# A change to a kernel

A Trainium2 kernel in raw Bass. Each change is traced through the code before it is run; then its result is given, and at the end why.

## The inputs

From the reference program:

~~~python
kernel_name = 'mk_seq_preln_d1_jaxref_r8_8ba3ef'
~~~

The reference program's inputs, by name, type and shape:

~~~text
L0_attn_x: float32 [4, 1024, 128]
L0_attn_Wq: float32 [128, 128]
L0_attn_bq: float32 [128]
L0_attn_Wk: float32 [128, 128]
L0_attn_bk: float32 [128]
L0_attn_Wv: float32 [128, 128]
L0_attn_bv: float32 [128]
L0_attn_Wo: float32 [128, 128]
L0_attn_bo: float32 [128]
L0_ffn_Wg: float32 [128, 8]
L0_ffn_Ws1: float32 [128, 256]
L0_ffn_Ws3: float32 [128, 256]
L0_ffn_Ws2: float32 [256, 128]
L0_ffn_We1: float32 [8, 128, 256]
L0_ffn_We3: float32 [8, 128, 256]
L0_ffn_We2: float32 [8, 256, 128]
~~~

## The kernel

This version passes the check below. Parts that the changes do not touch are left out, as marked.

~~~python
from contextlib import ExitStack
import concourse.bass as bass
from concourse import mybir
F32 = mybir.dt.float32
F32R = mybir.dt.float32r
BF16 = mybir.dt.bfloat16
U32 = mybir.dt.uint32
I32 = mybir.dt.int32
ACT = mybir.ActivationFunctionType
ALU = mybir.AluOpType
AX = mybir.AxisListType.X
P = 128
D = 128
B, S = 4, 1024
H, DH = 16, 8
# ... lines 16 to 20 left out
T = B * S // P
TB = S // P
HALF = S // 2
SC = 4
FF = 256
NE = 8
# ... lines 27 to 30 left out
BATCH = 3
ROW = D + NE
# ... lines 33 to 89 left out
def layer_kernel(nc, x, Wq, bq, Wk, bk, Wv, bv, Wo, bo, Wg, Ws1, Ws3, Ws2, We1, We3, We2, out):
    q_parts = nc.dram_tensor("q_parts", (B, H, 2 * DH + 2, S), F32).ap()
    k_parts = nc.dram_tensor("k_parts", (B, H, 2 * DH, S), F32).ap()
    heads_out = nc.dram_tensor("heads_out", (B * H, DH + 1, S), F32).ap()
    inverse = nc.dram_tensor("inverse", (B * H, S), F32).ap()
    x_tiles = x.rearrange("b (n p) d -> p (b n) d", p=P)
    out_tiles = out.rearrange("b (n p) d -> p (b n) d", p=P)
    with ExitStack() as ctx:
        def sb(name, shape, dt=F32, where=ctx):
            return where.enter_context(nc.sbuf_tensor(name, shape, dt))
        ident = sb("ident", [P, P])
        x_all = sb("x_all", [P, T, D])
        woT = sb("woT", [P, D])
        row_consts = sb("row_consts", [P, 2, D])
        wg = sb("wg", [P, NE])
# ... lines 105 to 108 left out
        with ExitStack() as attn:
            keep = dict(
                ident=ident, x_all=x_all, woT=woT, row_consts=row_consts, neg_half=neg_half, wg=wg,
# ... lines 112 to 122 left out
def prepare(nc, keep, x_tiles, Wq, bq, Wk, bk, Wv, bv, Wo, bo, Wg, Ws1, Ws3, Ws2, We1, We3, We2, q_parts, k_parts):
    ident, x_all = keep["ident"], keep["x_all"]
    semaphores = []
    with ExitStack() as ctx:
        def sb(name, shape, dt=F32):
            return ctx.enter_context(nc.sbuf_tensor(name, shape, dt))
# ... lines 129 to 145 left out
        xn = pair("xn", [P, SC, D])
# ... lines 147 to 151 left out
        ps = ctx.enter_context(nc.psum_tensor("ps_prep", [P, 8, 512], F32))
# ... lines 153 to 156 left out
        xn_done, xT_done, xh_done, xl_done = sems("xn_done"), sems("xT_done"), sems("xh_done"), sems("xl_done")
# ... lines 158 to 167 left out
        def _(sp):
            sp.dma_start(x_all[:, 0:TB, :], x_tiles[:, 0:TB, :]).then_inc(x_in, 16)
# ... lines 170 to 173 left out
            for n, b in enumerate((bv, bo)):
                sp.dma_start(keep["row_consts"][:, n, :], b.rearrange("(a n) -> a n", a=1).to_broadcast([P, D])).then_inc(b_in, 16)
            sp.dma_start(keep["wg"][:], Wg).then_inc(b_in, 16)
            sp.wait_ge(x_in, 16)
            for b in range(1, B):
                sp.dma_start(x_all[:, TB * b:TB * b + TB, :], x_tiles[:, TB * b:TB * b + TB, :]).then_inc(x_in, 16)
                sp.wait_ge(x_in, 16 * (b + 1))
            sp.wait_ge(pool_fills, 2)
            sp.dma_start(q_parts.rearrange("b h r c -> (b h) r c")[:, 2 * DH:2 * DH + 2, :], zeros[:]).then_inc(rows_out, 16)
# ... lines 183 to 187 left out
            for s in range(2):
                sp.sem_inc(stored[s], STORED)
            with sp.Fori(0, B) as b:
                for s in range(2):
                    cols = slice(HALF * s, HALF * s + HALF)
# ... lines 193 to 195 left out
                    sp.sem_inc(passed_sync, 1)
                    sp.dma_start(qd[:, DH:2 * DH, :], qh[s][:].bitcast(F32)).then_inc(stored[s], 16)
                    sp.wait_ge(kh_done[s], b + 1)
                    sp.sem_inc(passed_sync, 1)
                    sp.dma_start(kd[:, 0:DH, :], kh[s][:].bitcast(F32)).then_inc(stored[s], 16)
                    sp.wait_ge(ql_done[s], b + 2)
                    sp.sem_inc(passed_sync, 1)
                    sp.dma_start(qd[:, 0:DH, :], ql[s][:].bitcast(F32)).then_inc(stored[s], 16)
                    sp.wait_ge(kl_done[s], b + 2)
                    sp.sem_inc(passed_sync, 1)
                    sp.dma_start(kd[:, DH:2 * DH, :], kl[s][:].bitcast(F32)).then_inc(stored[s], 16)
# ... lines 207 to 210 left out
        def _(pool):
            mask, identb = keep["mask_bf"], keep["ident_bf"]
            nc.gpsimd.memset(ident[:], 0.0).then_inc(consts, 1)
# ... lines 214 to 232 left out
            for i in range(3):
                nc.gpsimd.memset(keep["v_one"][i][:, :, :, DH:DH + 1], 1.0).then_inc(pool_fills, 1)
# ... lines 235 to 247 left out
            for s in range(2):
                pool.sem_inc(ql_done[s], 1)
                pool.sem_inc(kl_done[s], 1)
# ... lines 251 to 257 left out
        def _(dve):
            w_psum = ps[:, 0, :].rearrange("p (n d) -> p n d", n=4)
            def statistics(c):
                dve.wait_ge(x_in, 16 * (c // 2) + 16)
                for t in range(SC * c, SC * c + SC):
                    nc.vector.bn_stats(stats[:, t, :], x_all[:, t, :]).then_inc(stats_step, 1)
                dve.wait_ge(stats_step, SC * c + SC)
                for t in range(SC * c, SC * c + SC):
                    ins = nc.vector.bn_aggr(mean_var[:, t, :], stats[:, t, :])
                ins.then_inc(mv_done, 1)
            def normalise(c):
                b, s = divmod(c, 2)
                dve.wait_ge(rstd_done, c + 1)
                dve.wait_ge(xT_done[s], b + 1)
                for t in range(SC):
                    n = SC * c + t
                    ins = nc.vector.tensor_scalar(xn[s][:, t, :], x_all[:, n, :], mean_var[:, n, 0:1], rstd[:, n:n + 1], ALU.subtract, ALU.mult)
                ins.then_inc(xn_done[s], 1)
            def low_part(c):
                b, s = divmod(c, 2)
                dve.wait_ge(xh_done[s], b + 1)
                nc.vector.tensor_tensor(xl[s][:], ps[:, s, :], xh[s][:].bitcast(F32), ALU.subtract).then_inc(xl_done[s], 1)
# ... lines 280 to 286 left out
            for s in range(2):
                dve.sem_inc(xl_done[s], 1)
                dve.sem_inc(v_out[s], 1)
# ... lines 290 to 306 left out
        def _(act):
# ... lines 308 to 312 left out
            nc.scalar.activation(w_hi[:], w_psum[:, 0:3, :], ACT.Copy).then_inc(w_hi_done, 1)
            nc.scalar.activation(keep["woT"][:], w_psum[:, 3, :], ACT.Copy).then_inc(w_hi_done, 1)
            act.wait_ge(b_in, 16 * 5)
            def high_part(b, s):
                act.wait_ge(xT_done[s], b + 2)
                act.wait_ge(v_done[s], b + 1)
                nc.scalar.activation(xh[s][:], ps[:, s, :], ACT.Copy).then_inc(xh_done[s], 1)
            def q_and_k(b, s):
                for full, high, f_done, h_done, mm_done, l_done, col in (
# ... lines 322 to 328 left out
                    nc.scalar.activation(high[s][:], full[s][:], ACT.Copy).then_inc(h_done[s], 1)
# ... lines 330 to 335 left out
            for s in range(2):
                act.sem_inc(qf_done[s], 1)
                act.sem_inc(kf_done[s], 1)
# ... lines 339 to 343 left out
        def _(pe):
# ... lines 345 to 349 left out
            def transpose_rows(b, s):
                pe.wait_ge(xn_done[s], b + 1)
                pe.wait_ge(xl_done[s], b + 1)
                for t in range(SC):
                    ins = nc.tensor.transpose(ps[:, s, P * t:P * t + P], xn[s][:, t, :], ident[:])
                ins.then_inc(xT_done[s], 1)
            def project(b, s):
                pe.wait_ge(xl_done[s], b + 2)
                for col, mm_done, f_done in ((0, q_done, qf_done), (1, k_done, kf_done)):
                    pe.wait_ge(f_done[s], b + 1)
                    o = ps[:, 2 + 2 * col + s, :]
                    nc.tensor.matmul(o, w_hi[:, col, :], xh[s][:], start=True, stop=False)
                    nc.tensor.matmul(o, w_hi[:, col, :], xl[s][:], start=False, stop=False)
                    nc.tensor.matmul(o, w_lo[:, col, :], xh[s][:], start=False, stop=True).then_inc(mm_done[s], 1)
                pe.wait_ge(v_out[s], b + 1)
                for t in range(SC):
                    o, c = ps[:, 6 + s, P * t:P * t + P], slice(P * t, P * t + P)
                    nc.tensor.matmul(o, xh[s][:, c], w_hi[:, 2, :], start=True, stop=False)
                    nc.tensor.matmul(o, xl[s][:, c], w_hi[:, 2, :], start=False, stop=False)
                    ins = nc.tensor.matmul(o, xh[s][:, c], w_lo[:, 2, :], start=False, stop=True)
                ins.then_inc(v_done[s], 1)
# ... lines 371 to 376 left out
            for s in range(2):
                pe.sem_inc(xT_done[s], 1)
                pe.sem_inc(v_done[s], 1)
# ... lines 380 to 386 left out
def attention(nc, keep, q_parts, k_parts, heads_out, inverse, Ws1, Ws3, We1, We3):
# ... lines 388 to 390 left out
    with ExitStack() as ctx:
        def sb(name, shape, dt=F32):
            return ctx.enter_context(nc.sbuf_tensor(name, shape, dt))
        def sem(name):
            return ctx.enter_context(nc.semaphore(name))
# ... lines 396 to 416 left out
        sums_in, sums_done = sem("sums_in"), sem("sums_done")
# ... lines 418 to 425 left out
        def _(sp):
# ... lines 427 to 441 left out
            def group(n, k, loads, following):
                if following:
                    put_max(n + 1, (k + 1) % 3)
                if loads:
                    sp.wait_ge(scores_done, HALVES * (n + 1) + 1)
                    sp.sem_inc(passed_load, 1)
# ... lines 448 to 450 left out
                for h in range(GH):
                    sp.dma_start(heads_out[bass.ds(GH * n + h, 1), :, :].rearrange("a r c -> (a r) c"),
                                 heads[ROWS * h:ROWS * h + DH + 1, :]).then_inc(heads_free, 16)
            sp.sem_inc(heads_free, 16 * GH)
# ... lines 455 to 461 left out
            for n in PEELED:
                if n == NG - 3:
                    sp.wait_ge(heads_free, 16 * GH * n)
                    for b in range(B - 1):
                        sp.dma_start(sums[:, b, :], sums_of(heads_out, b)).then_inc(sums_in, 16)
                if n == NG - 1:
                    sp.wait_ge(sums_done, 1)
                    for b in range(B - 1):
                        sp.dma_start(inverse_of(inverse, b), sums[:, b, :]).then_inc(sums_in, 16)
                group(n, n % 3, n + 3 < NG, n + 1 < NG)
            sp.wait_ge(heads_free, 16 * GH * (NG + 1))
            sp.wait_ge(sums_in, 16 * 2 * (B - 1))
        @block.gpsimd
        def _(pool):
            def group(n, k):
                for st in range(STEPS):
# ... lines 478 to 481 left out
                    pool.sem_inc(passed, 1)
# ... lines 483 to 486 left out
                    if st == 1:
                        src = keep["v_all"][:, bass.ds(n, 1), :, :].rearrange("p a j (h d) -> p (a j) h d", h=GH)
                        nc.gpsimd.tensor_copy(v_one[k][:, :, :, 0:DH], src).then_inc(v_ready, 1)
            for b in range(B):
                rows = keep["x_all"][:, TB * b:TB * b + TB, :]
                nc.gpsimd.tensor_tensor(rows, rows, keep["row_consts"][:, 1:2, :].to_broadcast([P, TB, D]), ALU.add).then_inc(bias_added, 1)
# ... lines 493 to 501 left out
        def _(act):
            def exp_half(n, it, k, hs):
# ... lines 504 to 510 left out
                nc.scalar.activation(probs[tau % 3][:, slot, HALF * half:HALF * half + HALF], ps_scores[:, hs % 3, :],
                                     ACT.Exp, scale=SCALE).then_inc(exp_done, 1)
            def copy_out(n, it, k, half, free):
# ... lines 514 to 519 left out
                nc.scalar.activation(heads[:, HALF * half:HALF * half + HALF], ps_out[:, half, :], ACT.Copy).then_inc(free, 1)
# ... lines 521 to 530 left out
            act.sem_inc(lower_free, 1)
            act.sem_inc(upper_free, 1)
# ... lines 533 to 536 left out
            for u in range(UNITS):
                nc.scalar.activation(keep["w13_hi"][:, u, :], raw_up(u), ACT.Copy).then_inc(ffw_hi, 1)
# ... lines 539 to 547 left out
        def _(dve):
# ... lines 549 to 584 left out
            dve.wait_ge(sums_in, 16 * (B - 1))
            nc.vector.reciprocal(sums[:], sums[:]).then_inc(sums_done, 1)
        @block.tensor
        def _(pe):
# ... lines 589 to 606 left out
            def transpose_max(m):
                pe.wait_ge(max_done, m + 1)
                nc.tensor.transpose(ps_max[0:32, 2, 0:P], row_max[:], keep["ident"][:]).then_inc(maxT_done, 1)
# ... lines 610 to 649 left out
            for k in range(3):
                pe.sem_inc(probs_free[k], 1)
# ... lines 652 to 668 left out
            with pe.Fori(0, ITERS) as it:
# ... lines 670 to 673 left out
def feed_forward(nc, keep, heads_out, inverse, out_tiles):
    x_rows = nc.dram_tensor("x_rows", (B * S + 1, ROW), F32).ap()
    y_rows = nc.dram_tensor("y_rows", (SLOTS * P, D), F32).ap()
    with ExitStack() as ctx:
        def sb(name, shape, dt=F32):
            return ctx.enter_context(nc.sbuf_tensor(name, shape, dt))
        gathers = [ctx.enter_context(nc.semaphore(f"gathered{i}")) for i in range(4)]
        ff = dict(
            row_gathers=gathers[:2], output_gathers=gathers[2:],
            x_hi=sb("x_hi_all", [P, B, S], F32R),
            x_lo=sb("x_lo_all", [P, B, S], F32R),
# ... lines 685 to 694 left out
        route(nc, keep, ff, heads_out, inverse, x_rows)
        experts(nc, keep, ff, x_rows, y_rows)
        combine(nc, keep, ff, y_rows, out_tiles)
def sums_of(heads_out, b):
    return heads_out[H * b:H * b + H, DH:DH + 1, :].rearrange("h a (q c) -> h (a q) c", c=P)
def inverse_of(inverse, b):
    return inverse[H * b:H * b + H, :].rearrange("h (q c) -> (h q) c", c=P)
def route(nc, keep, ff, heads_out, inverse, x_rows):
    ident, x_all = keep["ident"], keep["x_all"]
    with ExitStack() as ctx:
        def sb(name, shape, dt=F32):
            return ctx.enter_context(nc.sbuf_tensor(name, shape, dt))
        def pair(name, shape, dt=F32):
            return [sb(f"{name}{s}", shape, dt) for s in range(2)]
        def sem(name):
            return ctx.enter_context(nc.semaphore(name))
        def sems(name):
            return [sem(f"{name}{s}") for s in range(2)]
        o_raw = pair("o_raw", [P, HALF])
        over_sums = pair("over_sums", [P, HALF])
        last_sums = sb("last_sums", [P, P])
        oT = pair("oT", [P, HALF])
# ... lines 717 to 720 left out
        xn = pair("xn2", [P, SC, D])
        xT = pair("xT2", [P, HALF])
        gates = sb("gates", [P, T, NE])
# ... lines 724 to 736 left out
        chosen = ff["chosen"]
# ... lines 738 to 746 left out
        before = sb("before", [P, NE, NE])
# ... lines 748 to 750 left out
        diagonal = sb("diagonal", [P, 2, P])
        steps_diagonal = sb("steps_diagonal", [P, 2, 2, P])
        start_column = sb("start_column", [P, 2])
        step_columns = sb("step_columns", [P, 2, 2])
        past = sb("past", [P, SLOTS + BATCH, NE - 1])
        expert_f = sb("expert_f", [P, SLOTS + BATCH])
        ps = ctx.enter_context(nc.psum_tensor("ps_route", [P, 8, 512], F32))
        o_in, o_done, y_done, x1_done = sems("o_in"), sems("o_done"), sems("y_done"), sems("x1_done")
        stats_step, mv_done, eps_done, rstd_done = sem("stats_step2"), sem("mv_done2"), sem("eps_done2"), sem("rstd_done2")
        xn_done, xT_done, xT_out, logit_done, gate_exp = sems("xn_done2"), sems("xT_done2"), sems("xT_out2"), sems("logit_done"), sems("gate_exp")
        sums_in, sums_done = sem("sums_in"), sem("sums_done")
        xh_done, xl_done, xn_free = sems("xh_done2"), sems("xl_done2"), sems("xn_free2")
        const_step, chain, row_zero, rows_out, weights_done = sem("const_step"), sem("chain"), sem("row_zero"), sem("rows_out2"), sem("weights_done")
        member_done, counted, counts_out, scanned = sem("member_done"), sem("counted"), sem("counts_out"), sem("scanned")
        block = ctx.enter_context(nc.Block())
        CONSTS = 16
        @block.sync
        def _(sp):
            def load_heads(b, s):
                cols = slice(HALF * s, HALF * s + HALF)
                sp.wait_ge(o_done[s], b + 1)
                sp.dma_start(o_raw[s][:], heads_out[bass.ds(H * b, H), 0:DH, cols]).then_inc(o_in[s], 16)
                sp.dma_start(over_sums[s][:], inverse[bass.ds(H * b, H), cols].rearrange("h (a c) -> h a c", a=1).to_broadcast([H, DH, HALF])).then_inc(o_in[s], 16)
            sp.dma_start(last_sums[:], sums_of(heads_out, B - 1)).then_inc(sums_in, 16)
            for s in range(2):
                load_heads(0, s)
            sp.wait_ge(sums_done, 1)
            sp.dma_start(inverse_of(inverse, B - 1), last_sums[:]).then_inc(sums_in, 16)
            sp.wait_ge(sums_in, 32)
            with sp.Fori(1, B) as b:
                for s in range(2):
                    load_heads(b, s)
            sp.wait_ge(row_zero, 1)
            sp.dma_start(x_rows[B * S:B * S + 1, :], zero_row[:]).then_inc(rows_out, 16)
            for s in range(2):
                sp.sem_inc(xn_free[s], 16)
            with sp.Fori(0, B) as b:
                for s in range(2):
                    sp.wait_ge(xn_done[s], b + 1)
                    sp.dma_start(x_rows[bass.ds(S * b + HALF * s, HALF), 0:D].rearrange("(t p) d -> p t d", p=P), xn[s][:]).then_inc(xn_free[s], 16)
            sp.wait_ge(weights_done, 1)
            sp.dma_start(x_rows[0:B * S, D:ROW].rearrange("(t p) e -> p t e", p=P), weights[:]).then_inc(rows_out, 16)
            sp.wait_ge(rows_out, 32)
            for s in range(2):
                sp.wait_ge(xn_free[s], 16 * (B + 1))
        @block.gpsimd
        def _(pool):
            nc.gpsimd.memset(zero_row[:], 0.0).then_inc(row_zero, 1)
            for m in (upper, ones, same_expert, earlier):
                nc.gpsimd.memset(m[:], 1.0).then_inc(const_step, 1)
            for m, pattern, p_step in ((descending, [[-1, NE]], 0), (numbers, [[1, NE]], 0), (tile_counts, [[P, T]], 0),
                                       (run_tokens, [[0, NE], [P, T]], 0), (slot_numbers, [[1, SLOTS + BATCH]], 0),
                                       (ff["iota"], [[1, P]], 0), (ff["slot_index"], [[P, SLOTS + BATCH]], 1)):
                nc.gpsimd.iota(m[:], pattern=pattern, base=NE if m is descending else 0, channel_multiplier=p_step,
                               allow_small_or_imprecise_dtypes=True).then_inc(const_step, 1)
            pool.wait_ge(const_step, 11)
            nc.gpsimd.affine_select(out=upper[:], in_=upper[:], compare_op=ALU.is_ge, fill=0.0, base=0,
                                    pattern=[[1, P]], channel_multiplier=-1).then_inc(const_step, 1)
            nc.gpsimd.affine_select(out=earlier[:], in_=earlier[:], compare_op=ALU.is_gt, fill=0.0, base=0,
# ... lines 810 to 822 left out
        def _(dve):
            def tokens_of(c):
                return x_all[:, SC * c:SC * c + SC, :]
            def divide(c):
                b, s = divmod(c, 2)
                dve.wait_ge(o_in[s], 32 * b + 32)
                dve.wait_ge(y_done[s], b + 1)
                nc.vector.tensor_tensor(oT[s][:], o_raw[s][:], over_sums[s][:], ALU.mult).then_inc(o_done[s], 1)
            def statistics(c):
                b, s = divmod(c, 2)
                dve.wait_ge(y_done[s], b + 2)
                nc.vector.tensor_tensor(tokens_of(c), ps[:, s, :].rearrange("p (t d) -> p t d", t=SC), tokens_of(c), ALU.add).then_inc(x1_done[s], 1)
                dve.wait_ge(x1_done[s], b + 2)
                for t in range(SC):
                    nc.vector.bn_stats(stats[:, SC * c + t, :], x_all[:, SC * c + t, :]).then_inc(stats_step, 1)
                dve.wait_ge(stats_step, SC * c + SC)
                for t in range(SC):
                    ins = nc.vector.bn_aggr(mean_var[:, SC * c + t, :], stats[:, SC * c + t, :])
                ins.then_inc(mv_done, 1)
            def normalise(c):
                b, s = divmod(c, 2)
                dve.wait_ge(rstd_done, c + 1)
                dve.wait_ge(xn_free[s], 16 * b + 16)
                dve.wait_ge(xT_done[s], b + 1)
                for t in range(SC):
                    n = SC * c + t
                    ins = nc.vector.tensor_scalar(xn[s][:, t, :], x_all[:, n, :], mean_var[:, n, 0:1], rstd[:, n:n + 1], ALU.subtract, ALU.mult)
                ins.then_inc(xn_done[s], 1)
            def low_part(c):
                b, s = divmod(c, 2)
                dve.wait_ge(xT_out[s], b + 1)
                nc.vector.tensor_tensor(ff["x_lo"][:, b, HALF * s:HALF * s + HALF], ps[:, 2 + s, :],
                                        ff["x_hi"][:, b, HALF * s:HALF * s + HALF].bitcast(F32), ALU.subtract).then_inc(xl_done[s], 1)
            for s in range(2):
                dve.sem_inc(o_done[s], 1)
# ... lines 858 to 872 stand in the diff
                done[0] += 1
                dve.wait_ge(chain, done[0])
            def over_experts(ap):
                return ap.rearrange("p (t a) -> p t a", a=1).to_broadcast([P, T, NE])
            def over_tiles(ap):
                return ap.rearrange("p (a e) -> p a e", a=1).to_broadcast([P, T, NE])
            for s in range(2):
                dve.wait_ge(gate_exp[s], B + 1)
            dve.wait_ge(const_step, CONSTS)
            then(nc.vector.tensor_scalar(gates[:], gates[:], 1.0, None, ALU.add))
            then(nc.vector.reciprocal(gates[:], gates[:]))
            for k, (source, greatest) in enumerate(((gates, best), (rest, second))):
                then(nc.vector.reduce_max(greatest[:], source[:], AX))
                then(nc.vector.tensor_tensor(equal[:], source[:], over_experts(greatest[:]), ALU.is_equal))
                then(nc.vector.tensor_tensor(equal[:], equal[:], over_tiles(descending[:]), ALU.mult))
                then(nc.vector.reduce_max(pick[:], equal[:], AX))
                then(nc.vector.tensor_tensor(chosen[k][:], over_tiles(descending[:]), over_experts(pick[:]), ALU.is_equal))
                if k == 0:
                    then(nc.vector.scalar_tensor_tensor(out=rest[:], in0=chosen[0][:], scalar=-4.0, in1=gates[:], op0=ALU.mult, op1=ALU.add))
# ... lines 892 to 896 left out
            nc.vector.sem_inc(member_done, 1)
# ... lines 898 to 900 left out
            then(nc.vector.tensor_tensor(weights[:], gates[:], both[:], ALU.mult))
            then(nc.vector.tensor_tensor(weights[:], weights[:], over_experts(total[:]), ALU.mult))
            nc.vector.sem_inc(weights_done, 1)
            inclusive = ps[:, 4, 0:NE * T]
            run_counts = ps[:, 4, NE * T:2 * NE * T].rearrange("p (e t) -> p e t", e=NE)
            dve.wait_ge(counted, 1)
            then(nc.vector.tensor_copy(counts[:], ps[:, 5, 0:2 * P].rearrange("p (h r) -> p h r", h=2)))
            nc.vector.sem_inc(counts_out, 1)
            then(nc.vector.tensor_copy(ff["table"][:, :, 0:P], ps[:, 6, 0:2 * P].rearrange("p (h r) -> p h r", h=2)))
            then(nc.vector.reduce_sum(n_expert[:], run_counts, AX))
            then(nc.vector.tensor_tensor(over[:], n_expert[:].rearrange("p (e a) -> p e a", a=1).to_broadcast([P, NE, T]),
                                         tile_counts[:].rearrange("p (a t) -> p a t", a=1).to_broadcast([P, NE, T]), ALU.is_gt))
            then(nc.vector.reduce_sum(n_tiles[:], over[:], AX))
            then(nc.vector.tensor_tensor(before[:], earlier[:], n_tiles[:].rearrange("p (a e) -> p a e", a=1).to_broadcast([P, NE, NE]), ALU.mult))
# ... lines 915 to 917 left out
            then(nc.vector.scalar_tensor_tensor(out=starts[:, 0, :].rearrange("p (e t) -> p e t", e=NE),
                                                in0=base[:].rearrange("p (e a) -> p e a", a=1).to_broadcast([P, NE, T]), scalar=float(P),
                                                in1=ps[:, 7, 0:NE * T].rearrange("p (e t) -> p e t", e=NE), op0=ALU.mult, op1=ALU.add))
            eye2 = ident[:].rearrange("p (a c) -> p a c", a=1).to_broadcast([P, 2, P])
            eye4 = ident[:].rearrange("p (a b c) -> p a b c", a=1, b=1).to_broadcast([P, 2, 2, P])
# ... lines 923 to 926 left out
            then(nc.vector.tensor_tensor(steps_diagonal[:], starts_step[:].rearrange("p k (h r) -> p k h r", h=2), eye4, ALU.mult))
            then(nc.vector.reduce_sum(step_columns[:], steps_diagonal[:], AX))
            then(nc.vector.tensor_copy(ff["table"][:, :, P:P + 2], step_columns[:].rearrange("p k h -> p h k")))
            then(nc.vector.tensor_tensor(ff["place"][:].rearrange("p e t -> p (e t)"), inclusive, starts[:, 0, :], ALU.add))
            then(nc.vector.scalar_tensor_tensor(out=ff["slot_start"][:],
                                                in0=slot_numbers[:].rearrange("p (a j) -> p a j", a=1).to_broadcast([P, 2, SLOTS + BATCH]), scalar=-float(P),
                                                in1=start_column[:].rearrange("p (h a) -> p h a", a=1).to_broadcast([P, 2, SLOTS + BATCH]),
                                                op0=ALU.mult, op1=ALU.add))
            then(nc.vector.tensor_tensor(past[:], end[:, 0:NE - 1].rearrange("p (a e) -> p a e", a=1).to_broadcast([P, SLOTS + BATCH, NE - 1]),
                                         slot_numbers[:].rearrange("p (j a) -> p j a", a=1).to_broadcast([P, SLOTS + BATCH, NE - 1]), ALU.is_le))
            then(nc.vector.reduce_sum(expert_f[:], past[:], AX))
            then(nc.vector.tensor_copy(ff["slot_expert"][:], expert_f[:]))
            then(nc.vector.tensor_tensor(ff["slot_onehot"][:], expert_f[:, 0:SLOTS].rearrange("p (j a) -> p j a", a=1).to_broadcast([P, SLOTS, NE]),
                                         numbers[:].rearrange("p (a e) -> p a e", a=1).to_broadcast([P, SLOTS, NE]), ALU.is_equal))
        @block.scalar
# ... lines 942 to 983 stand in the diff
            nc.tensor.matmul(ps[:, 4, NE * T:2 * NE * T], ones[:], flat, start=True, stop=True)
            for h in range(2):
                nc.tensor.matmul(ps[:, 5, P * h:P * h + P], flat[:, P * h:P * h + P], ones[:], start=True, stop=True)
            for h in range(2):
                ins = nc.tensor.matmul(ps[:, 6, P * h:P * h + P], member_step[:, P * h:P * h + P], upper[:], start=True, stop=True)
            ins.then_inc(counted, 1)
            pe.wait_ge(counts_out, 1)
            for h in range(2):
                ins = nc.tensor.matmul(ps[:, 7, P * h:P * h + P], counts[:, h, :], same_expert[:], start=True, stop=True)
            ins.then_inc(scanned, 1)
def experts(nc, keep, ff, x_rows, y_rows):
    ident = keep["ident"]
    with ExitStack() as ctx:
        def sb(name, shape, dt=F32):
            return ctx.enter_context(nc.sbuf_tensor(name, shape, dt))
        def sem(name):
            return ctx.enter_context(nc.semaphore(name))
        def sems(name, n=2):
            return [sem(f"{name}{s}") for s in range(n)]
        RING = 2 * BATCH
# ... lines 1004 to 1010 left out
        rows = sb("rows", [P, RING, ROW])
# ... lines 1012 to 1018 left out
        y = [sb(f"y{g}", [P, BATCH, D]) for g in range(2)]
# ... lines 1020 to 1025 left out
        gathered, wt_step, wt_done = ff["row_gathers"], sem("wt_step"), sem("wt_done")
        xT_done, xh_done, xl_done = sem("xT_done3"), sem("xh_done3"), sem("xl_done3")
# ... lines 1028 to 1033 left out
        def steps(eng, body):
            for v in range(BATCH, RING):
                body(v - RING, -1, v)
            with eng.Fori(0, ITERS - 1) as it:
# ... lines 1038 to 1041 left out
        def there(t):
            return not isinstance(t, int) or 0 <= t < SLOTS
        def wait_free(eng, semaphore, count):
            if not isinstance(count, int) or count > 0:
                eng.wait_ge(semaphore, count)
        @block.sync
        def _(sp):
            for g in range(2):
                sp.sem_inc(y_free[g], 16)
            with sp.Fori(0, ITERS) as it:
                for g in range(2):
                    sp.wait_ge(y_out, RING * it + BATCH * g + BATCH)
                    sp.dma_start(y_rows[bass.ds((RING * it + BATCH * g) * P, BATCH * P), :].rearrange("(i p) d -> p i d", p=P), y[g][:]).then_inc(y_free[g], 16)
# ... lines 1055 to 1057 left out
        def _(pool):
            with pool.Fori(0, ITERS) as it:
                for g in range(2):
                    pool.wait_ge(ids_done, 2 * it + g + 1)
                    pool.wait_ge(xT_done, RING * it + BATCH * g + BATCH)
                    pool.wait_ge(wt_done, 2 * it + g + 1)
                    pool.sem_inc(passed, 1)
                    for i in range(BATCH):
                        nc.gpsimd.indirect_dma_start(rows[:, BATCH * g + i, :], None, x_rows,
                                                     bass.IndirectOffsetOnAxis(ap=tokens[g][i][:, 0:1], axis=0)).then_inc(gathered[g], 16)
        @block.vector
        def _(dve):
            def reach(q):
                for i in range(BATCH):
                    for h in range(2):
                        ins = nc.vector.tensor_scalar(run_reached[i][:, h, :], ff["iota"][:], ff["slot_start"][:, h, bass.ds(BATCH * q + i, 1)], None, ALU.is_ge)
                ins.then_inc(reached, 1)
            def find_tokens(q, g):
                dve.wait_ge(looked_up, q + 1)
                nc.vector.tensor_tensor(within[:], ff["slot_index"][:, bass.ds(BATCH * q, BATCH)], ps_run[:, :, P], ALU.subtract).then_inc(ids_step, 1)
                dve.wait_ge(ids_step, 3 * q + 1)
                nc.vector.tensor_tensor(passed_by[:], ps_run[:, :, 0:P],
                                        within[:].rearrange("p (j a) -> p j a", a=1).to_broadcast([P, BATCH, P]), ALU.is_le).then_inc(ids_step, 1)
# ... lines 1081 to 1086 left out
            def take_weights(q, it, g):
                dve.wait_ge(gathered[g], 16 * BATCH * it + 16 * BATCH)
                nc.vector.tensor_tensor(row_weights[:], rows[:, BATCH * g:BATCH * g + BATCH, D:ROW],
                                        ff["slot_onehot"][:, bass.ds(BATCH * q, BATCH), :], ALU.mult).then_inc(wt_step, 1)
# ... lines 1091 to 1093 left out
            def body(j, it, v):
                batch = j // BATCH if isinstance(j, int) else 2 * it + v // BATCH
                g_next, q_next = (v // BATCH + 1) % 2, batch + 1
                if v % BATCH == 0 and there(j + 3):
                    take_weights(q_next, it + (v + BATCH) // RING, g_next)
                if there(j + 3):
                    dve.wait_ge(xh_done, j + 4)
                    nc.vector.tensor_tensor(xl[(v + 3) % 2][:], ps_xT[:, 0:P], xh[(v + 3) % 2][:].bitcast(F32), ALU.subtract).then_inc(xl_done, 1)
                if there(j + 2):
# ... lines 1103 to 1106 left out
                if there(j + 9):
# ... lines 1108 to 1111 left out
            dve.sem_inc(wt_done, 2)
# ... lines 1113 to 1115 left out
            for k in range(TOP):
                nc.vector.tensor_tensor(placed[:], ff["place"][:].rearrange("p e t -> p t e"), ff["chosen"][k][:], ALU.mult).then_inc(place_step, 1)
# ... lines 1118 to 1120 left out
                nc.vector.tensor_scalar(ff["position"][:, k, :], place_sum[:], -1.0, None, ALU.add).then_inc(place_step, 1)
# ... lines 1122 to 1124 left out
        def _(act):
            def body(j, it, v):
                if there(j + 3):
                    act.wait_ge(xT_done, RING + j + 4)
                    nc.scalar.activation(xh[(v + 3) % 2][:], ps_xT[:, 0:P], ACT.Copy).then_inc(xh_done, 1)
                if there(j + 2):
# ... lines 1131 to 1133 left out
                if there(j + 1):
                    a = (v + 1) % 2
                    act.wait_ge(hT_done, j + 2)
                    nc.scalar.activation(hidT[a][:], ps_hT[:, a, 0:FF], ACT.Copy).then_inc(hT_out, 1)
                if there(j):
# ... lines 1139 to 1141 left out
                    nc.scalar.activation(y[v // BATCH][:, v % BATCH, :], ps_y[:, v % 2, 0:D], ACT.Copy).then_inc(y_out, 1)
            steps(act, body)
        @block.tensor
        def _(pe):
            def look_up(q):
                pe.wait_ge(reached, q + 1)
                wait_free(pe, ids_done, q)
                for i in range(BATCH):
                    for h in range(2):
                        ins = nc.tensor.matmul(ps_run[:, i, :], run_reached[i][:, h, :], ff["table"][:, h, :], start=(h == 0), stop=(h == 1))
                ins.then_inc(looked_up, 1)
            here = {}
            def load_experts(j):
                values = nc.values_load_multi_w_load_instructions(
                    ff["slot_expert"][0:1, bass.ds(j, RING + 2)], engines=(mybir.EngineType.PE,), min_val=0, max_val=NE - 1,
                    skip_runtime_bounds_check_because="each is a sum of seven comparisons")[1]
                here.clear()
                here.update(enumerate(values))
            def body(j, it, v):
                if v == 0:
                    load_experts(j)
                wait_free(pe, xl_done, min(j + 3, SLOTS) if isinstance(j, int) else j + 3)
                if there(j + 3):
                    w = (v + 3) % RING
                    if v % BATCH == 0:
                        pe.wait_ge(gathered[w // BATCH], 16 * BATCH * (it + (v + 3) // RING) + 16 * BATCH)
                    nc.tensor.transpose(ps_xT[:, 0:P], rows[:, w, 0:D], ident[:]).then_inc(xT_done, 1)
                if there(j + 2):
                    a = (v + 2) % 2
                    e = bass.ds(here[v + 2 if not isinstance(j, int) or j >= 0 else v + 2 - RING], 1)
                    hi, lo = (keep[name][:, e, :].rearrange("p a c -> p (a c)") for name in ("w13_hi", "w13_lo"))
                    nc.tensor.matmul(ps_up[:, a, :], xh[a][:], hi, start=True, stop=False)
                    nc.tensor.matmul(ps_up[:, a, :], xl[a][:], hi, start=False, stop=False)
                    nc.tensor.matmul(ps_up[:, a, :], xh[a][:], lo, start=False, stop=True).then_inc(up_done, 1)
                if v % BATCH == 1 and there(j + 8):
                    look_up((j - 1) // BATCH + 3 if isinstance(j, int) else 2 * it + v // BATCH + 3)
                if there(j + 1):
                    a = (v + 1) % 2
                    pe.wait_ge(hid_done, j + 2)
                    for c in range(2):
                        ins = nc.tensor.transpose(ps_hT[:, a, P * c:P * c + P], hid[a][:, P * c:P * c + P], ident[:])
                    ins.then_inc(hT_done, 1)
                if there(j):
                    pe.wait_ge(hT_out, j + 1)
                    for c in range(2):
                        ins = nc.tensor.matmul(ps_y[:, v % 2, 0:D], hidT[v % 2][:, P * c:P * c + P],
                                               keep["w2"][:, bass.ds(here[v], 1), c, :].rearrange("p a d -> p (a d)"), start=(c == 0), stop=(c == 1))
                    ins.then_inc(down_done, 1)
            load_experts(0)
            pe.sem_inc(xT_done, RING)
            for q in range(2):
                look_up(q)
            steps(pe, body)
def combine(nc, keep, ff, y_rows, out_tiles):
    x_all = keep["x_all"]
    with ExitStack() as ctx:
        def sb(name, shape, dt=F32):
            return ctx.enter_context(nc.sbuf_tensor(name, shape, dt))
        def sem(name):
            return ctx.enter_context(nc.semaphore(name))
# ... lines 1202 to 1206 left out
        routed = [sb(f"routed{s}", [P, GATHERS, D]) for s in range(2)]
        act_out = [sb(f"act_out_s{i}", [P, HALF]) for i in range(2)]
        hidT = [sb(f"hidT_s{i}", [P, HALF]) for i in range(2)]
        y = [sb(f"y_s{s}", [P, SC, D]) for s in range(2)]
        ps_up = ctx.enter_context(nc.psum_tensor("ps_up_s", [P, 2, 2, 512], F32))
        ps_y = ctx.enter_context(nc.psum_tensor("ps_y_s", [P, 2, 512], F32))
        places_ready, gathered, up_done, act_done, hid_done = sems("places_ready"), ff["output_gathers"], sems("up_done_s"), sems("act_done_s"), sems("hid_done_s")
# ... lines 1214 to 1217 left out
        def _(sp):
            for s in range(2):
                sp.sem_inc(y_free[s], 16)
            with sp.Fori(0, CHUNKS_OUT // 2) as it:
                for s in range(2):
                    sp.wait_ge(y_out[s], it + 2)
                    sp.dma_start(out_tiles[:, bass.ds(TB * it + SC * s, SC), :], y[s][:]).then_inc(y_free[s], 16)
# ... lines 1225 to 1227 left out
        def _(pool):
            with pool.Fori(0, CHUNKS_OUT // 2) as it:
                for s in range(2):
                    pool.wait_ge(places_ready[s], it + 1)
                    pool.wait_ge(y_out[s], it + 1)
                    pool.sem_inc(passed, 1)
                    for i in range(GATHERS):
                        nc.gpsimd.indirect_dma_start(routed[s][:, i, :], None, y_rows,
                                                     bass.IndirectOffsetOnAxis(ap=places[s][i][:, 0:1], axis=0)).then_inc(gathered[s], 16)
        @block.vector
        def _(dve):
            def put_places(it, s):
                for k in range(TOP):
                    for t in range(SC):
                        n = bass.ds(TB * it + SC * s + t, 1)
                        ins = nc.vector.tensor_copy(places[s][k * SC + t][:], ff["position"][:, k, n])
                ins.then_inc(places_ready[s], 1)
            def body(it, s, more):
                rows = x_all[:, bass.ds(TB * it + SC * s, SC), :]
# ... lines 1247 to 1251 left out
                nc.vector.scalar_tensor_tensor(out=rows, in0=ps_y[:, s, :].rearrange("p (t d) -> p t d", t=SC), scalar=1.0 / (1 + TOP),
                                               in1=rows, op0=ALU.mult, op1=ALU.add).then_inc(shared_added[s], 1)
# ... lines 1254 to 1257 left out
                nc.vector.tensor_tensor(rows, rows, routed[s][:, 0:SC, :], ALU.add).then_inc(first_added[s], 1)
                dve.wait_ge(first_added[s], it + 1)
                dve.wait_ge(y_free[s], 16 * it + 16)
                nc.vector.tensor_tensor(y[s][:], rows, routed[s][:, SC:GATHERS, :], ALU.add).then_inc(y_out[s], 1)
            for s in range(2):
                dve.sem_inc(y_out[s], 1)
                put_places(0, s)
            with dve.Fori(0, CHUNKS_OUT // 2 - 1) as it:
# ... lines 1266 to 1270 left out
        def _(act):
            for c in range(2):
                act.sem_inc(hid_done[c], 1)
            with act.Fori(0, CHUNKS_OUT // 2) as it:
# ... lines 1275 to 1280 left out
        def _(pe):
            def up(it, s):
                for c in range(2):
                    pe.wait_ge(hid_done[c], 2 * it + s + 1)
                    for k in range(2):
                        col = FF * k + P * c
                        hi, lo = keep["w13_hi"][:, NE, col:col + P], keep["w13_lo"][:, NE, col:col + P]
                        xh, xl = (ff[n][:, bass.ds(it, 1), HALF * s:HALF * s + HALF].rearrange("p a c -> p (a c)") for n in ("x_hi", "x_lo"))
# ... lines 1289 to 1292 left out
            for s in range(2):
                pe.sem_inc(down_done[s], 1)
                pe.sem_inc(shared_added[s], 1)
            with pe.Fori(0, CHUNKS_OUT // 2) as it:
# ... lines 1297 to 1308 left out
def kernel(**inputs):
# ... lines 1310 to 1318 left out
    out = nc.dram_tensor("out_x", (B, S, D), F32, kind="ExternalOutput").ap()
# ... lines 1320 to 1322 left out
~~~

## The check

Each version is built for the chip and then run in the instruction-level simulator with its race detector on. The run must end, and the outputs must be finite and agree with the reference within bounds. A version can fail by a data race, a semaphore race, a deadlock, NaN or inf, wrong values, a read of memory that it has not written, or a refusal by the build. The simulator fills memory that was never written with NaN and refuses most reads of bytes that still belong to an earlier tile.

## Change 1, to the kernel above

~~~diff
--- before.py
+++ after.py
@@ -858,15 +858,15 @@
             dve.wait_ge(sums_in, 16)
             nc.vector.reciprocal(last_sums[:], last_sums[:]).then_inc(sums_done, 1)
             divide(0)
-            for c in range(2 * B):
+            for c in range(2 * B + 2):
                 if c + 1 < 2 * B:
                     divide(c + 1)
-                statistics(c)
-            for c in range(2 * B + 1):
                 if c < 2 * B:
-                    normalise(c)
-                if c > 0:
-                    low_part(c - 1)
+                    statistics(c)
+                if 0 < c <= 2 * B:
+                    normalise(c - 1)
+                if c > 1:
+                    low_part(c - 2)
             done = [0]
             def then(ins):
                 ins.then_inc(chain, 1)
@@ -942,42 +942,55 @@
         def _(act):
             for s in range(2):
                 act.sem_inc(gate_exp[s], 1)
-            with act.Fori(0, B) as b:
-                for s in range(2):
-                    cols = slice(HALF * s, HALF * s + HALF)
-                    act.wait_ge(xT_done[s], b + 2)
-                    act.wait_ge(logit_done[s], b + 1)
-                    nc.scalar.activation(ff["x_hi"][:, bass.ds(b, 1), cols].rearrange("p a c -> p (a c)"), ps[:, 2 + s, :], ACT.Copy).then_inc(xh_done[s], 1)
-                    nc.scalar.activation(xT[s][:], ps[:, 2 + s, :], ACT.Copy).then_inc(xT_out[s], 1)
-                for s in range(2):
-                    act.wait_ge(logit_done[s], b + 2)
-                    nc.scalar.activation(gates[:, bass.ds(TB * b + SC * s, SC), :], ps[:, 4 + s, 0:SC * NE].rearrange("p (t e) -> p t e", t=SC),
-                                         ACT.Exp, scale=-1.0).then_inc(gate_exp[s], 1)
+            def copy_rows(c):
+                b, s = divmod(c, 2)
+                act.wait_ge(xT_done[s], b + 2)
+                act.wait_ge(logit_done[s], b + 1)
+                nc.scalar.activation(ff["x_hi"][:, b, HALF * s:HALF * s + HALF], ps[:, 2 + s, :], ACT.Copy).then_inc(xh_done[s], 1)
+                nc.scalar.activation(xT[s][:], ps[:, 2 + s, :], ACT.Copy).then_inc(xT_out[s], 1)
+            def gate(c):
+                b, s = divmod(c, 2)
+                act.wait_ge(logit_done[s], b + 2)
+                nc.scalar.activation(gates[:, SC * c:SC * c + SC, :], ps[:, 4 + s, 0:SC * NE].rearrange("p (t e) -> p t e", t=SC),
+                                     ACT.Exp, scale=-1.0).then_inc(gate_exp[s], 1)
+            for c in range(2 * B + 1):
+                if c < 2 * B:
+                    copy_rows(c)
+                if c > 0:
+                    gate(c - 1)
         @block.tensor
         def _(pe):
             for s in range(2):
                 for free in (y_done, x1_done, xT_done, xl_done, logit_done):
                     pe.sem_inc(free[s], 1)
-            with pe.Fori(0, B) as b:
-                for s in range(2):
-                    pe.wait_ge(o_done[s], b + 2)
-                    pe.wait_ge(x1_done[s], b + 1)
-                    for t in range(SC):
-                        ins = nc.tensor.matmul(ps[:, s, P * t:P * t + P], oT[s][:, P * t:P * t + P], keep["woT"][:], start=True, stop=True)
-                    ins.then_inc(y_done[s], 1)
-            with pe.Fori(0, B) as b:
-                for s in range(2):
-                    pe.wait_ge(xn_done[s], b + 1)
-                    pe.wait_ge(xl_done[s], b + 1)
-                    pe.wait_ge(gate_exp[s], b + 1)
-                    for t in range(SC):
-                        ins = nc.tensor.transpose(ps[:, 2 + s, P * t:P * t + P], xn[s][:, t, :], ident[:])
-                    ins.then_inc(xT_done[s], 1)
-                for s in range(2):
-                    pe.wait_ge(xT_out[s], b + 1)
-                    for t in range(SC):
-                        ins = nc.tensor.matmul(ps[:, 4 + s, NE * t:NE * t + NE], xT[s][:, P * t:P * t + P], keep["wg"][:], start=True, stop=True)
-                    ins.then_inc(logit_done[s], 1)
+            def project(c):
+                b, s = divmod(c, 2)
+                pe.wait_ge(o_done[s], b + 2)
+                pe.wait_ge(x1_done[s], b + 1)
+                for t in range(SC):
+                    ins = nc.tensor.matmul(ps[:, s, P * t:P * t + P], oT[s][:, P * t:P * t + P], keep["woT"][:], start=True, stop=True)
+                ins.then_inc(y_done[s], 1)
+            def transpose_rows(c):
+                b, s = divmod(c, 2)
+                pe.wait_ge(xn_done[s], b + 1)
+                pe.wait_ge(xl_done[s], b + 1)
+                for t in range(SC):
+                    ins = nc.tensor.transpose(ps[:, 2 + s, P * t:P * t + P], xn[s][:, t, :], ident[:])
+                ins.then_inc(xT_done[s], 1)
+            def logits(c):
+                b, s = divmod(c, 2)
+                pe.wait_ge(xT_out[s], b + 1)
+                pe.wait_ge(gate_exp[s], b + 1)
+                for t in range(SC):
+                    ins = nc.tensor.matmul(ps[:, 4 + s, NE * t:NE * t + NE], xT[s][:, P * t:P * t + P], keep["wg"][:], start=True, stop=True)
+                ins.then_inc(logit_done[s], 1)
+            for c in range(2 * B + 3):
+                if c < 2 * B:
+                    project(c)
+                if 1 < c < 2 * B + 2:
+                    transpose_rows(c - 2)
+                if c > 2:
+                    logits(c - 3)
             pe.wait_ge(member_done, 1)
             flat = member[:].rearrange("p e t -> p (e t)")
             nc.tensor.matmul(ps[:, 4, 0:NE * T], upper[:], flat, start=True, stop=True)
~~~

### Trace

1. Hunks in order.
 - DVE, `def _(dve)` of `route`: two loops (divide/statistics, then normalise/low_part) become one loop `for c in range(2 * B + 2)`. Touches `oT`, `x_all`, `xn`, `x_lo`, banks 0 to 3, and the semaphores `o_done`, `x1_done`, `mv_done`, `xn_done`, `xl_done`. The waits inside the helpers are unchanged.
 - ACT: `Fori` becomes `copy_rows(c)` and `gate(c - 1)`, unrolled. Touches `x_hi`, `xT`, `gates`, and banks 2 to 5.
 - PE: two `Fori` loops become `project(c)`, `transpose_rows(c - 2)`, `logits(c - 3)`. Banks 0 to 5. The wait on `gate_exp` moves from the transpose to `logits`.
 - SP and Pool are not altered.

2. Operands and indices. `ff["x_hi"][:, b, HALF * s:HALF * s + HALF]` is [P, 512], as is `ps[:, 2 + s, :]`. `gates[:, SC * c:SC * c + SC, :]` with c = 2b + s starts at 8b + 4s, which equals `TB * b + SC * s` with TB = 8. For c = 7 it covers tiles 28 to 31 of T = 32. All are in range, and no new memory kind appears for any engine. No buffer is added. This closes.

3. Trip counts, B = 4. DVE c runs 0..9: `divide` 1..7 after `divide(0)`; `statistics` 0..7; `normalise(c - 1)` for c = 1..8 gives 0..7; `low_part(c - 2)` for c = 2..9 gives 0..7. PE c runs 0..10: `project` 0..7, `transpose_rows` for c = 2..9 gives 0..7, `logits` for c = 3..10 gives 0..7. ACT c runs 0..8: `copy_rows` 0..7 and `gate` 0..7. Each helper runs eight times, so final counts such as `gate_exp[s]` = 1 + 4 = `B + 1` are kept.

4. Does moving the `gate_exp` wait leave bank 4 + s open? The logits matmul writes `ps[:, 4 + s, ...]`, and the reader is `gate`. `logits(c)` waits `gate_exp[s] >= b + 1`, met for b = 1 by preset 1 plus `gate` of b = 0. The transpose writes banks 2 + s only, which `gate` does not read. The transpose's overwrite of bank 2 + s needs `copy_rows(c - 2)` and `low_part(c - 2)` done: it waits `xl_done[s] >= b + 1`, and `low_part` waits `xT_out[s]`, incremented by the second of ACT's two copies. ScalarE's queue is strict FIFO by the Trainium skill's PSUM page, but the same page separates issue from completion, so whether the first copy is covered is asked here. `low_part` also reads the `x_hi` that the first copy writes, and waits only on `xT_out`. These waits are the same as before the change, and the pairing of these three instructions is not altered; the skill does not state completion order for ACT here, so this stays a minor open point rather than a finding of this diff.

5. Do PE, ACT and DVE form a cycle among themselves? Middle trip c = 4.
 - DVE: `divide(5)` needs `project(3)`; `statistics(4)` needs `project(4)`; `normalise(3)` needs `transpose_rows(1)`; `low_part(2)` needs `copy_rows(2)`.
 - PE: `project(4)` needs `divide(4)` (DVE trip 3) and `statistics(2)`; `transpose_rows(2)` needs `normalise(2)` (DVE trip 3) and `low_part(0)` (DVE trip 2); `logits(1)` needs `copy_rows(1)` and the preset of `gate_exp[1]`.
 - ACT: `copy_rows(2)` needs `transpose_rows(2)` and `logits(0)` (PE trip 3); the preceding `gate(0)` needs `logits(0)` as well.
 Every edge goes to an earlier item in another queue or to an item of the same trip that does not lead back. These three engines have no cycle. The last trips drain the same way: PE trip 9 has `transpose_rows(7)` after `normalise(7)` of DVE trip 8, and PE trip 10 has only `logits(7)`.

6. Does SP, which the diff leaves alone, still fit? `normalise` waits `dve.wait_ge(xn_free[s], 16 * b + 16)`, so `normalise(0)` needs `xn_free[0] >= 16`. The printed source of the first 16 is in SP: `sp.sem_inc(xn_free[s], 16)`. It stands after `with sp.Fori(1, B) as b:` with `load_heads(b, s)`, and the stores, which add the rest, stand later still.

7. SP by hand. `load_heads(b, s)` begins with `sp.wait_ge(o_done[s], b + 1)`. `o_done[s]` starts at 1 by DVE's `dve.sem_inc(o_done[s], 1)` and gains 1 per `divide`.
 - (0,0), (0,1): need 1, met.
 - `sums_done` is met by DVE's reciprocal, before `divide(0)`; then `sums_in` reaches 32.
 - (1,0): `o_done[0] >= 2`, needs `divide(0)`.
 - (1,1): `o_done[1] >= 2`, needs `divide(1)`.
 - (2,0): `o_done[0] >= 3`, needs `divide(2)`.
 - (2,1): `o_done[1] >= 3`, needs `divide(3)`.
 - (3,0): needs `divide(4)`; (3,1): needs `divide(5)`.
 Only after all of these does SP reach `row_zero` and the increment of `xn_free`.

8. DVE by hand.
 - Before the loop: `divide(0)`, `o_done[0]` = 2.
 - c = 0: `divide(1)` makes `o_done[1]` = 2; `statistics(0)` completes after `project(0)`.
 - c = 1: `divide(2)` waits `o_in[0] >= 64`, which load (1,0) delivers, and makes `o_done[0]` = 3; `statistics(1)` completes; then `normalise(0)` waits `xn_free[0] >= 16`.
 `divide(3)` is in trip c = 2, behind this wait in the same program.

9. Is the circle closed? SP passes (2,0) and stops at (2,1) with `o_done[1]` = 2 against 3. DVE stops at `normalise(0)` with `xn_free[0]` = 0 against 16. SP needs `divide(3)`, which follows `normalise(0)`; DVE needs SP's `sem_inc`, which follows the loads. In the code before, all eight divides were issued in the first DVE loop, before any `normalise`, so SP had passed its loads and the preset.

10. Could an omitted line supply the 16? SP ends with `sp.wait_ge(xn_free[s], 16 * (B + 1))` = 80, and the printed increments give 16 + 4 × 16 = 80. The count is complete without another source, and a second preset would let that final wait pass before the last store. The name `xn_free` is `xn_free2` in hardware terms and is made only in `route`. The suspicion stands.

11. What the others do meanwhile: PE runs `project(0)`, `project(1)`, and `project(2)` (`o_done[0] >= 3`, `x1_done[0] >= 2`, both met), then waits in `transpose_rows(0)` for `xn_done[0] >= 1`. ACT waits in `copy_rows(0)` for `xT_done[0] >= 2`. Neither can free SP or DVE. Pool's rstd lines are left out, but even with `rstd_done` met the wait on `xn_free` holds.

12. Weighing. Shapes, trip counts and the three-engine order hold. The SP/DVE circle is certain on every schedule and is met at the second trip, before any new overlap of `xn`, banks 2 to 5 or `x_rows` can act. The point of step 4 is older than the diff and is not reached, since `copy_rows(0)` never starts. The forecast is a hang in `route`.

Verdict before the run: it deadlocks (chance of passing: 3 in 100).

### Result

The version deadlocked.

~~~text
DeadlockException: Deadlock detected!
simulate(): machine quiescent with 17 timeline(s) still parked — deadlock:
  core 0 I-6509: parked on SemWait { wait: SyncWait { sync_type: semaphore, id: 144, ant_name: Some("mv_done2"), wait_mode: sem_ge_imm, wait_value: Some(3), wait_reg: None }, receive_overhead_ns: 35 }
  core 0 I-6573: parked on SemWait { wait: SyncWait { sync_type: semaphore, id: 163, ant_name: Some("xn_free20"), wait_mode: sem_ge_imm, wait_value: Some(16), wait_reg: None }, receive_overhead_ns: 11 }
  core 0 I-6829: parked on SemWait { wait: SyncWait { sync_type: semaphore, id: 149, ant_name: Some("xT_done20"), wait_mode: sem_ge_imm, wait_value: Some(2), wait_reg: None }, receive_overhead_ns: 4 }
  core 0 I-6907: parked on SemWait { wait: SyncWait { sync_type: semaphore, id: 147, ant_name: Some("xn_done20"), wait_mode: sem_ge_imm, wait_value: Some(1), wait_reg: None }, receive_overhead_ns: 12 }
[cut]
~~~

## Trying a fix

Steps 6 to 9 found this: I-6573 is DVE's `normalise(0)`, parked on `xn_free20` >= 16. The rest follows: I-6907 on `xn_done20`, I-6829 on `xT_done20`, and `mv_done2` >= 3 lacks `statistics(2)`. The message is cut. The stores must also come between loads, since `normalise(2)` needs 32.

~~~diff
--- before.py
+++ after.py
@@ -778,15 +778,17 @@
             sp.dma_start(inverse_of(inverse, B - 1), last_sums[:]).then_inc(sums_in, 16)
             sp.wait_ge(sums_in, 32)
-            with sp.Fori(1, B) as b:
+            def store_rows(b, s):
+                sp.wait_ge(xn_done[s], b + 1)
+                sp.dma_start(x_rows[bass.ds(S * b + HALF * s, HALF), 0:D].rearrange("(t p) d -> p t d", p=P), xn[s][:]).then_inc(xn_free[s], 16)
+            for s in range(2):
+                sp.sem_inc(xn_free[s], 16)
+            for b in range(1, B):
                 for s in range(2):
                     load_heads(b, s)
+                    store_rows(b - 1, s)
             sp.wait_ge(row_zero, 1)
             sp.dma_start(x_rows[B * S:B * S + 1, :], zero_row[:]).then_inc(rows_out, 16)
             for s in range(2):
-                sp.sem_inc(xn_free[s], 16)
-            with sp.Fori(0, B) as b:
-                for s in range(2):
-                    sp.wait_ge(xn_done[s], b + 1)
-                    sp.dma_start(x_rows[bass.ds(S * b + HALF * s, HALF), 0:D].rearrange("(t p) d -> p t d", p=P), xn[s][:]).then_inc(xn_free[s], 16)
+                store_rows(B - 1, s)
             sp.wait_ge(weights_done, 1)
             sp.dma_start(x_rows[0:B * S, D:ROW].rearrange("(t p) e -> p t e", p=P), weights[:]).then_inc(rows_out, 16)
~~~

With chunk c = 2b + s, SP now loads c + 2 after `divide(c)` and then stores c after `normalise(c)`, in DVE trip c + 1. That trip needs only load c + 2, already issued, and store c - 2. Counts stay at 16 + 4 × 16 = 80 per `xn_free`. The main risk is a race in the merged order that the deadlock hid; the waits on `xn`, `oT`, `xT` and the banks appear to cover each reuse. Chance of passing: 85 in 100.

The patched version passed the check.

The pass confirms that the early preset and the alternated stores remove the deadlock; the patched version was not run on a chip. This cures the fault and keeps the merged pipeline. It gives up some lookahead and SP's `Fori` loops: load c + 3 waits behind store c's `xn_done`. The forecast's "needs only" is true of SP alone: `divide` also waits for `y_done`, and `normalise` for `rstd_done` and `xT_done`.

## Why change 1 failed

The rule comes from the code: SP runs its program in order, so a preset placed behind waits arrives only after them, and `normalise` must not stand before a `divide` on which those waits depend. Before the change all divides preceded any `normalise`, so SP cleared its loads first.

A chip would hang too: the Trainium skill's page on debugging hangs lists an unsatisfiable set of semaphore waits as a cause.

The trace in hindsight. The forecast before the first run was right. Steps 7 to 9 decided it.

Step 9 is false in "all eight divides were issued in the first DVE loop": that loop issued seven, `divide(1)` to `divide(7)`, and `divide(0)` stood before it. The conclusion holds.

Step 10 is false in "`xn_free` is `xn_free2` in hardware terms": the pair is named `xn_free20` and `xn_free21`, and the message prints the first. The result confirms step 10's finding that no hidden line supplies the 16.

Step 11 assigned the left-out rstd lines to Pool. The message names no engine for `mv_done2`, but in `route` only Pool's program has left-out lines that can wait on it while DVE is parked in `normalise(0)`. Step 4's point about the two ScalarE copies also stands in the patched version; its simulator pass does not settle it for a chip.

To carry over. When separate loops on one engine are merged or its work is otherwise reordered, rerun by hand the untouched queues that serve it, here SP: check that each preset, load or store that a wait counts can be reached without anything that stands behind that wait.
